# A change to a kernel

A Trainium2 kernel in raw Bass. Each change is traced through the code before it is run; then its result is given, and at the end why.

## The inputs

From the reference program:

~~~python
kernel_name = 'mk_seq_preln_d1_jaxref_r8_daf3a8'
~~~

The reference program's inputs, by name, type and shape:

~~~text
L0_attn_x: float32 [1, 2048, 256]
L0_attn_global_tokens: float32 [1, 16, 256]
L0_attn_ln_scale: float32 [256]
L0_attn_ln_bias: float32 [256]
L0_attn_Wq: float32 [256, 256]
L0_attn_Wk: float32 [256, 256]
L0_attn_Wv: float32 [256, 256]
L0_attn_Wo: float32 [256, 256]
L0_ffn_gate_w: float32 [64, 256]
L0_ffn_w_gate: float32 [64, 176, 256]
L0_ffn_w_up: float32 [64, 176, 256]
L0_ffn_w_down: float32 [64, 256, 176]
L0_ffn_sh_gate: float32 [352, 256]
L0_ffn_sh_up: float32 [352, 256]
L0_ffn_sh_down: float32 [256, 352]
~~~

## The kernel

This version passes the check below. Parts that the changes do not touch are left out, as marked.

~~~python
from contextlib import ExitStack
import concourse.bass as bass
from concourse import mybir
F32 = mybir.dt.float32
BF16 = mybir.dt.bfloat16
I32 = mybir.dt.int32
U32 = mybir.dt.uint32
ALU = mybir.AluOpType
ACT = mybir.ActivationFunctionType
AX = mybir.AxisListType
P = 128
T, D = 2048, 256
NT = T // P
DC = D // P
H, HD, G, WIN = 16, 16, 16, 32
BLK = 64
NB = P // BLK
WK = WIN + BLK
NK = WK + G
RG = 4
NJ = H // RG
HV = HD + 1
EX, TOPK, F, FS = 64, 6, 176, 352
CAP = 2 * ((T * TOPK + EX - 1) // EX)
MAIN = 256
TPE = CAP // P
# ... lines 27 to 33 stand in the diff
BIG = 1 << 15
UN = 4
SG = 512
class Step:
    def __init__(self, off, i=None, coef=0):
        self.off, self.i, self.coef = off, i, coef
    def __add__(self, n):
        return Step(self.off + n, self.i, self.coef)
    def __sub__(self, n):
        return self + -n
    def times(self, per, n=0):
        const = per * self.off + n
        return const if self.i is None else self.i * (per * self.coef) + const
    def turn(self, per, n=0, ring=UN):
        const = per * (self.off // ring) + n
        return const if self.i is None else self.i * (per * self.coef // ring) + const
    @property
    def slot(self):
        return self.off % UN
    @property
    def odd(self):
        return self.off % 2
# ... lines 56 to 64 stand in the diff
        def sem(name):
            return ctx.enter_context(nc.semaphore(name))
        def sem2(name, n=2):
            return [sem(f"{name}{j}") for j in range(n)]
        PS = ctx.enter_context(nc.psum_tensor("PS", [P, 8, 512], F32))
        passed = sem("passed")
        def hold(e, sm, value):
            e.wait_ge(sm, value)
            if not isinstance(value, int):
                e.sem_inc(passed, 1)
        ident = sb("ident", [P, P])
        tri = sb("tri", [P, P], BF16)
        ones = sb("ones", [P, P], BF16)
# ... lines 78 to 86 stand in the diff
        gate_s = sb("gate_s", [P, DC, EX])
# ... lines 88 to 95 stand in the diff
        mv1 = sb("mv1", [P, NT, 2])
        mv2 = sb("mv2", [P, NT, 2])
        rstd1 = sb("rstd1", [P, NT])
# ... lines 99 to 112 left out
        SM = sb("SM", [P, 2, H, NK])
# ... lines 114 to 116 left out
        AO = sb("AO", [P, 2, D])
        AOT = sb("AOT", [P, 2, DC, P])
        X1 = sb("X1", [P, NT, D])
        XR = sb("XR", [P, 2, ROW])
# ... lines 121 to 130 left out
        hot = sb("hot", [P, TOPK, EX])
        hotp = sb("hotp", [P, TOPK, EX])
        M = sb("M", [P, EX], BF16)
        Macc = sb("Macc", [P, EX], BF16)
        place = sb("place", [P, EX])
# ... lines 136 to 151 stand in the diff
        XET = sb("XET", [P, 2, DC, MAIN])
        hit = sb("hit", [P, 2, TOPK])
        wsel = sb("wsel", [P, UN, 2])
        lost = sb("lost", [P, 2])
        dest = sb("dest", [P, UN, 2], I32)
# ... lines 157 to 168 stand in the diff
        dve_b, dve_c, dve_d = sem("dve_b"), sem("dve_c"), sem("dve_d")
        pool_d = sem("pool_d")
        norm_ready = sem("norm_ready")
# ... lines 172 to 176 left out
        vw_loaded = sem2("vw_loaded")
        s_done, s_read = sem("s_done"), sem("s_read")
        max_ready, exp_ready = sem("max_ready"), sem("exp_ready")
        pt_done, pt_evac, pv_done = sem("pt_done"), sem("pt_evac"), sem("pv_done")
        ao_ready = sem("ao_ready")
        aot_done, aot_evac = sem("aot_done"), sem("aot_evac")
# ... lines 183 to 197 stand in the diff
        dve_e = sem("dve_e")
        et_done, et_evac = sem("et_done"), sem("et_evac")
        gu_done, gt_done = sem("gu_done"), sem("gt_done")
# ... lines 201 to 208 stand in the diff
        AOT_ps = PS[:, 4, 0:D].rearrange("p (c q) -> p c q", c=DC)
        X2T_ps = PS[:, 4, D:2 * D].rearrange("p (c q) -> p c q", c=DC)
        XT_ps = PS[:, 5, 0:D].rearrange("p (c q) -> p c q", c=DC)
        V_ps = PS[:, 5, D:2 * D]
        O_ps = PS[:, 5, 0:H * HV].rearrange("p (h v) -> p h v", h=H)
        WO_ps = PS[:, 6, 0:D]
# ... lines 215 to 227 left out
        def in_flight(engine, step):
            for j in range(UN):
                step(Step(j))
            with engine.Fori(0, EX // UN - 2) as i:
                for j in range(UN):
                    step(Step(UN + j, i, UN))
            for j in range(UN):
                step(Step(EX - UN + j))
        def has(e):
            return e.i is not None or 0 <= e.off < EX
        def has_a(s):
            return s.i is not None or s.off < NT
        def has_b(s):
            return s.i is not None or 1 <= s.off <= NT
        def has_c(s):
            return s.i is not None or 2 <= s.off <= NT + 1
# ... lines 244 to 250 stand in the diff
        ctx.enter_context(nc.allow_low_precision(reason="whole numbers up to 16"))
        block = ctx.enter_context(nc.Block())
        @block.sync
        def _(sp):
            for q in range(4):
                n = NT // 4
                sp.dma_start(X1[:, q * n:(q + 1) * n, :], x[q * n * P:(q + 1) * n * P, :].rearrange("(t p) d -> p t d", p=P))\
                  .then_inc(x_loaded[q], 16)
            chunk = "(c p) n -> p c n"
            sp.dma_start(lns[:, 0, :], ln_s).then_inc(w_loaded, 16)
            sp.dma_start(lns[:, 1, :], ln_b).then_inc(w_loaded, 16)
# ... lines 262 to 275 stand in the diff
                if has_a(s):
                    hold(sp, v_evac, s.times(1, 1))
                    if not s.first(2):
                        hold(sp, pv_done, s.times(RG, -RG))
                    sp.dma_start(VW[WIN:WK, s.odd, 0], VS[0:BLK, s.odd]).then_inc(vw_loaded[s.odd], 16)
# ... lines 281 to 316 stand in the diff
            pe.wait_ge(init_done, 1)
            for c in range(DC):
                for d in range(DC):
                    pe.matmul(PS[:, 6, c * G:(c + 1) * G], wk_s[:, d, c * P:(c + 1) * P], gT[:, d, :],
                              start=(d == 0), stop=(d == DC - 1))
            for d in range(DC):
                mm = pe.matmul(PS[WK:NK, 7, 0:D], gT[:, d, :], wv_s[:, d, :], start=(d == 0), stop=(d == DC - 1),
                               tile_position=(0, WK))
            mm.then_inc(glob_done, 1)
            def scores(b):
# ... lines 327 to 329 left out
                for half in range(2):
                    for c in range(DC):
                        for k in range(NB):
                            for g in (2 * half, 2 * half + 1):
                                r = slice(32 * g, 32 * g + 32)
                                mm = pe.matmul(S_ps[:, g, NB * c + k, :],
                                               QT[r, b.odd, c, k].rearrange("p e q -> p (e q)"),
                                               KW[r, b.odd, c, k, :], start=True, stop=True)
                    mm.then_inc(s_done, 1)
            def step(s):
# ... lines 340 to 342 left out
                if has_c(s):
                    pe.wait_ge(ao_ready, c.times(1, 1))
                    for k in range(DC):
                        mm = pe.transpose(AOT_ps[:, k, :], AO[:, c.odd, k * P:(k + 1) * P], ident[:, :])
                if has_d(s):
                    pe.wait_ge(x2_ready, d.times(1, 1))
                    for k in range(DC):
                        mm = pe.transpose(X2T_ps[:, k, :], XR[:, d.odd, k * P:(k + 1) * P], ident[:, :])
                if has_c(s) or has_d(s):
                    mm.then_inc(aot_done, 1)
                if has_a(s):
# ... lines 354 to 358 left out
                    for k in range(DC):
                        mm = pe.transpose(XT_ps[:, k, :], XN[:, a.odd, k * P:(k + 1) * P], ident[:, :])
                    mm.then_inc(xt_done, 1)
                if has_c(s):
# ... lines 363 to 365 left out
                    for k in range(DC):
                        mm = pe.matmul(WO_ps, AOT[:, c.odd, k, :], wo_s[:, k, :], start=(k == 0), stop=(k == DC - 1))
                    mm.then_inc(wo_done, 1)
                if has_a(s):
# ... lines 370 to 372 left out
                    for ps, w in ((Q_ps, wq_s), (K_ps, wk_s)):
                        for k in range(DC):
                            for m in range(DC):
                                mm = pe.matmul(ps[:, k, :], w[:, m, k * P:(k + 1) * P], xnT[:, a.odd, m, :],
                                               start=(m == 0), stop=(m == DC - 1))
                    mm.then_inc(qk_done, 1)
                    for m in range(DC):
                        mm = pe.matmul(V_ps, xnT[:, a.odd, m, :], wv_s[:, m, :], start=(m == 0), stop=(m == DC - 1))
                    mm.then_inc(v_done, 1)
                if has_d(s):
# ... lines 383 to 387 left out
                    for k in range(DC):
                        mm = pe.matmul(gate_ps, X2T[:, d.odd, k, :], gate_s[:, k, :], start=(k == 0), stop=(k == DC - 1))
                    mm.then_inc(gate_done, 1)
                if has_b(s):
                    def transposes(n):
                        pe.wait_ge(exp_ready, b.times(RG, 1 + n))
                        for k in range(NJ):
                            mm = pe.transpose(PT_ps[:, n, k, :], SM[:, b.odd, NJ * n + k, :], ident[:, :])
                        mm.then_inc(pt_done, 1)
                    def values(n):
                        pe.wait_ge(pt_evac, b.times(RG, n + 1))
                        if n == 0:
                            lo = 48 * (b.off // 2) + 48 - (0 if b.odd else 16)
                            pe.wait_ge(vw_loaded[b.odd], lo if b.i is None else b.i * 48 + lo)
                            pe.wait_ge(v_evac, min(b.off + 2, NT) if b.i is None else b.times(1, 2))
                        for k in range(DC):
                            for e in range(2):
                                h = 8 * k + 2 * n + e
                                for q in range(NB):
                                    mm = pe.matmul(O_ps[q * BLK:(q + 1) * BLK, h, :],
                                                   PT[0:NK, n % 2, NB * k + q, e * BLK:(e + 1) * BLK],
                                                   VW[0:NK, b.odd, q, h, :], start=True, stop=True)
                        mm.then_inc(pv_done, 1)
# ... lines 411 to 423 left out
            def shared(g):
                for f in range(3):
# ... lines 426 to 432 left out
                    for u, w in enumerate((shg_s, shu_s)):
                        for d in range(DC):
                            mm = pe.matmul(PS[0:fw, 2 * par + u, :], w[:, d, f * P:f * P + fw],
                                           X2all[:, d, bass.ds(g.times(SG), SG)], start=(d == 0), stop=(d == DC - 1))
                    mm.then_inc(sh_done, 1)
                pe.wait_ge(sh_mul, g.times(3, 3))
                for t in range(SG // P):
                    if not (g.first() and t < 2):
                        pe.wait_ge(sh_add, g.times(SG // P, t - 1))
                    for f in range(3):
                        fw = min(P, FS - f * P)
                        mm = pe.matmul(PS[:, 4 + t % 2, 0:D], SH[0:fw, f, t * P:(t + 1) * P], shd_s[0:fw, f, :],
                                       start=(f == 0), stop=(f == 2))
# ... lines 446 to 464 stand in the diff
                        for d in range(DC):
                            mm = pe.transpose(PS[:, e.odd, d * MAIN + t * P:d * MAIN + (t + 1) * P],
                                              XG[:, e.slot, t, d * P:(d + 1) * P], ident[:, :])
                    mm.then_inc(et_done, 1)
                def hidden(e):
                    j, q = e.slot, e.odd
                    pe.wait_ge(ew_loaded[j], e.turn(48, 48 + base * 48 // UN))
# ... lines 472 to 474 left out
                    for u in range(2):
                        for d in range(DC):
                            mm = pe.matmul(PS[:, 2 + q, u * MAIN:u * MAIN + n], W1[:, j, d, u * P:(u + 1) * P],
                                           XET[:, q, d, 0:n], start=(d == 0), stop=(d == DC - 1))
                    mm.then_inc(gu_done, 1)
                    for d in range(DC):
                        mm = pe.matmul(PS[0:W1C - 2 * P, TAIL[q], 0:n], W1[:, j, d, 2 * P:W1C], XET[:, q, d, 0:n],
                                       start=(d == 0), stop=(d == DC - 1))
                    mm.then_inc(gt_done, 1)
                def down(e):
                    j, q = e.slot, e.odd
                    pe.wait_ge(h_ready, e.times(2, 2 * base + 2))
                    if base or not e.first(2):
                        pe.wait_ge(y_ready, e.times(1, base - 1))
# ... lines 489 to 496 stand in the diff
                        hidden(e + 1)
                    if has(e + 2):
                        rows_t(e + 2)
                    down(e)
                rows_t(Step(0))
                rows_t(Step(1))
                hidden(Step(0))
                in_flight(pe, step)
# ... lines 505 to 518 stand in the diff
            gk = PS[:, 6, 0:DC * G].rearrange("p (c g) -> p c g", c=DC)
            for t in range(2):
                for k in range(NB):
                    act.copy(KW[:, t, :, k, WK:NK], gk)
                    a = act.copy(VW[WK:NK, t, k, :, 0:HD], PS[WK:NK, 7, 0:D].rearrange("p (h v) -> p h v", h=H))
# ... lines 524 to 536 left out
            def step(s):
# ... lines 538 to 545 left out
                if has_d(s):
                    act.wait_ge(aot_done, d.times(1, 2))
                    act.copy(X2T[:, d.odd], X2T_ps)
                    act.copy(X2all[:, :, bass.ds(d.times(P), P)], X2T_ps).then_inc(x2t_evac, 1)
# ... lines 550 to 561 left out
                if has_a(s):
# ... lines 563 to 575 left out
                    if not s.first(2):
                        p = a - 1
                        lo = 48 * (p.off // 2) + 48 - (0 if p.odd else 16)
                        act.wait_ge(vw_loaded[p.odd], lo if p.i is None else p.i * 48 + lo)
# ... lines 580 to 601 left out
            def shared(g):
                for f in range(3):
# ... lines 604 to 607 left out
                    act.activation(SS[0:fw, f % 2, :], PS[0:fw, 2 * (f % 2), :], ACT.Silu).then_inc(sh_silu, 1)
# ... lines 609 to 611 left out
            act.wait_ge(cmax_ready, 1)
            most = act.value_load(cmax[0:1, 0:1], min_val=0, max_val=T)
            def experts(base, nt):
                n = nt * P
                def silus(e):
                    q = e.odd
                    act.wait_ge(gu_done, e.times(1, base + 1))
                    if base or not e.first(2):
                        act.wait_ge(h_ready, e.times(2, 2 * base - 2))
                    act.activation(SL[:, q, 0, 0:n], PS[:, 2 + q, 0:n], ACT.Silu).then_inc(silu_ready, 1)
                    act.wait_ge(gt_done, e.times(1, base + 1))
                    act.activation(SL[0:FT, q, 1, 0:n], PS[0:FT, TAIL[q], 0:n], ACT.Silu).then_inc(silu_ready, 1)
                def weighted(e):
                    act.wait_ge(dn_done, e.times(1, base + 1))
                    act.wait_ge(idx_ready, e.times(1, base + 1))
                    if base or not e.first(UN):
                        act.wait_ge(y_stored[e.slot], e.turn(16 * nt, base // UN * 32))
                    for t in range(nt):
                        i = act.mul(YE[:, e.slot, t, :], PS[:, 5 + e.odd, t * D:(t + 1) * D], wsel[:, e.slot, t:t + 1])
                    i.then_inc(y_ready, 1)
                def step(e):
                    if has(e + 1):
                        silus(e + 1)
                    weighted(e)
                silus(Step(0))
                in_flight(act, step)
            experts(0, MAIN // P)
            with act.If(most > MAIN):
                experts(EX, TPE - MAIN // P)
                act.wait_ge(cmax_ready, 1)
            with act.Else():
# ... lines 643 to 648 stand in the diff
            dve.memset(Macc[:, :], 0.0)
            dve.memset(XR[:, :, :], 0.0)
            dve.memset(ones[:, :], 1.0).then_inc(dconst, 1)
            dve.wait_ge(init_done, 1)
            dve.tensor_reduce(parity[:, :], ident[:, :].rearrange("p (b e d) -> p e b d", e=2, d=HD), AX.XY, ALU.add)\
               .then_inc(dconst, 1)
            dve.wait_ge(dconst, 2)
            class Chain:
                def __init__(self, sem, s, per, base=0):
                    self.sem, self.s, self.per, self.n, self.base = sem, s, per, 0, base
                def __call__(self, ins, held=False):
# ... lines 660 to 662 left out
                    if held:
                        hold(dve, self.sem, value)
# ... lines 665 to 680 left out
            for t in range(NT):
                if t % (NT // 4) == 0:
                    dve.wait_ge(x_loaded[t // (NT // 4)], 16)
                dve.bn_stats(stats[:, t, :], X1[:, t, :]).then_inc(stat1, 1)
# ... lines 685 to 735 left out
            def signal(ins, sm, s):
                ins.then_inc(sm, 1)
                dve.wait_ge(sm, s.times(1, 1))
            def step(s):
# ... lines 740 to 746 left out
                if has_c(s):
                    xr = XR[:, c.odd, :]
                    dve.wait_ge(wo_done, c.times(1, 1))
                    dve.wait_ge(res_ready, 4)
                    x1 = X1[:, bass.ds(c.times(1), 1), :].rearrange("p t d -> p (t d)")
# ... lines 752 to 758 stand in the diff
                    xr = XR[:, d.odd, :]
                    dve.wait_ge(gate_done, d.times(1, 1))
                    signal(dve.tensor_reduce(gmax[:, :], gate_ps, AX.X, ALU.max, negate=True), gmax_ready, d)
# ... lines 762 to 770 left out
                    ld(dve.tensor_scalar(slotf[:, d.odd, :], idx, float(CAP), -float(BIG * (CAP - 1)), ALU.mult, ALU.add))
                    ld(dve.tensor_tensor(hot[:, :, :], iota_e[:, :].unsqueeze(1).broadcast_to([P, TOPK, EX]),
                                         idx.unsqueeze(2).broadcast_to([P, TOPK, EX]), ALU.is_equal))
                    signal(dve.tensor_reduce(M[:, :], hot[:, :, :].rearrange("p k e -> p e k"), AX.X, ALU.add),
                           m_ready, d)
                    ld(dve.tensor_reduce(wsum[:, :], top[:, 0:TOPK], AX.X, ALU.add))
# ... lines 777 to 783 stand in the diff
                    if not b.first(2):
                        dve.wait_ge(aot_done, b.times(1, -1))
                    lb(dve.reciprocal(rden[:, :], O_ps[:, :, HD]))
                    signal(dve.tensor_tensor(AO[:, b.odd, :].rearrange("p (h v) -> p h v", h=H), O_ps[:, :, 0:HD],
                                             rden[:, :].unsqueeze(2).broadcast_to([P, H, HD]), ALU.mult), ao_ready, b)
# ... lines 789 to 793 left out
            dve.tensor_reduce(cmaxf[:, :], cnt_ps, AX.X, ALU.max).then_inc(dconst, 1)
            dve.wait_ge(dconst, 3)
            dve.tensor_copy(cmax[:, :], cmaxf[:, :]).then_inc(cmax_ready, 1)
            def shared(g):
                for f in range(3):
                    fw = min(P, FS - f * P)
                    dve.wait_ge(sh_silu, g.times(3, f + 1))
                    if not g.first() and f == 0:
                        dve.wait_ge(shd_done, g.times(SG // P))
                    dve.tensor_tensor(SH[0:fw, f, :], SS[0:fw, f % 2, :], PS[0:fw, 2 * (f % 2) + 1, :],
                                      ALU.mult).then_inc(sh_mul, 1)
                for t in range(SG // P):
                    dve.wait_ge(shd_done, g.times(SG // P, t + 1))
# ... lines 807 to 819 stand in the diff
                n = nt * P
# ... lines 821 to 827 stand in the diff
                    token = XG[:, j, 0:nt, META + 2 * TOPK]
                    hh = hit[:, 0:nt, :]
# ... lines 830 to 838 stand in the diff
                    if base or not e.first(2):
                        dve.wait_ge(gt_done, e.times(1, base - 1))
                    dve.tensor_copy(XET[:, e.odd, :, 0:n],
                                    PS[:, e.odd, :].rearrange("p (c n) -> p c n", c=DC)[:, :, 0:n]).then_inc(et_evac, 1)
                def products(e):
                    q = e.odd
                    dve.wait_ge(silu_ready, e.times(2, 2 * base + 1))
                    if base or not e.first(2):
                        dve.wait_ge(dn_done, e.times(1, base - 1))
                    dve.tensor_tensor(HE[:, q, 0, 0:n], SL[:, q, 0, 0:n], PS[:, 2 + q, MAIN:MAIN + n], ALU.mult)\
                       .then_inc(h_ready, 1)
                    dve.wait_ge(silu_ready, e.times(2, 2 * base + 2))
                    dve.tensor_tensor(HE[0:FT, q, 1, 0:n], SL[0:FT, q, 1, 0:n], PS[64:64 + FT, TAIL[q], 0:n], ALU.mult)\
                       .then_inc(h_ready, 1)
                def step(e):
                    if has(e + 1):
                        products(e + 1)
                    if has(e + 2):
                        rows_t(e + 2)
                    if has(e + 1):
                        choices(e + 1)
                rows_t(Step(0))
                rows_t(Step(1))
                choices(Step(0))
                products(Step(0))
                in_flight(dve, step)
# ... lines 865 to 873 stand in the diff
            def link(ins):
                count[0] += 1
                ins.then_inc(cst, 1)
                pool.wait_ge(cst, count[0])
            link(pool.memset(ident[:, :], 0.0))
            link(pool.affine_select(out=ident[:, :], in_=ident[:, :], compare_op=ALU.not_equal, fill=1.0, base=0,
                                    pattern=[[-1, P]], channel_multiplier=1))
            link(pool.memset(tri[:, :], 1.0))
            link(pool.affine_select(out=tri[:, :], in_=tri[:, :], compare_op=ALU.is_gt, fill=0.0, base=0,
                                    pattern=[[1, P]], channel_multiplier=-1))
            link(pool.memset(mask[:, :, :, :], 0.0))
            for e in range(2):
                for t in range(2):
                    for k in range(NB):
                        mk = mask[e * BLK:(e + 1) * BLK, t, k, 0:WK]
                        link(pool.affine_select(out=mk, in_=mk, compare_op=ALU.is_gt, fill=NEG, base=0,
                                                pattern=[[1, WK]], channel_multiplier=-1))
# ... lines 891 to 906 stand in the diff
                pool.tensor_tensor(X1[:, q * n:(q + 1) * n, :], X1[:, q * n:(q + 1) * n, :], XA[:, q * n:(q + 1) * n, :],
                                   ALU.add).then_inc(res_ready, 1)
# ... lines 909 to 915 left out
            def step(s):
                if has_d(s):
                    d = s - 3
                    hold(pool, pos_evac, d.times(1, 1))
                    lp = PoolChain(d)
                    lp(pool.tensor_tensor(hotp[:, :, :], hot[:, :, :],
                                          place[:, :].unsqueeze(1).broadcast_to([P, TOPK, EX]), ALU.mult))
                    lp(pool.tensor_tensor(Macc[:, :], Macc[:, :], M[:, :], ALU.add))
                    w = EX // 2
                    while w:
                        lp(pool.tensor_tensor(hotp[:, :, 0:w], hotp[:, :, 0:w], hotp[:, :, w:2 * w], ALU.add))
                        w //= 2
# ... lines 928 to 996 stand in the diff
    from concourse import mybir as _mybir
    from concourse.bass_utils import run_bass_kernel_spmd as _run
# ... lines 999 to 1001 left out
    w1 = _np.zeros((EX, D, W1C), wg.dtype)
# ... lines 1003 to 1025 left out
~~~

## The check

Each version is built for the chip and then run in the instruction-level simulator with its race detector on. The run must end, and the outputs must be finite and agree with the reference within bounds. A version can fail by a data race, a semaphore race, a deadlock, NaN or inf, wrong values, a read of memory that it has not written, or a refusal by the build. The simulator fills memory that was never written with NaN and refuses most reads of bytes that still belong to an earlier tile.

## Change 1, to the kernel above

~~~diff
--- before.py
+++ after.py
@@ -27,7 +27,8 @@
 FT = F - P
 W1C = 2 * P + 64 + FT
 META = D
-ROW = 280
+ROW = 272
+ZW = 2176
 LN_EPS = 1e-5
 SM_SCALE = float(HD) ** -0.5
 NEG = -1e30
@@ -56,9 +57,9 @@
     def first(self, n=1):
         return self.i is None and self.off < n
 def build(nc, x, glob, ln_s, ln_b, wq, wk, wv, wo, gate, w1, w2, shg, shu, shd, out):
-    table = nc.dram_tensor("slot_table", (EX * CAP, 1), I32, kind="Internal").ap()
-    rows = nc.dram_tensor("token_rows", (T + 1, ROW), F32, kind="Internal").ap()
-    acc = nc.dram_tensor("acc", (T + CAP, D), F32, kind="Internal").ap()
+    rows = nc.dram_tensor("expert_rows", (EX * CAP, ROW), F32, kind="Internal").ap()
+    acc_a = nc.dram_tensor("acc_a", (T + CAP, D), F32, kind="Internal").ap()
+    acc_b = nc.dram_tensor("acc_b", (T + CAP, D), F32, kind="Internal").ap()
     with ExitStack() as ctx:
         def sb(name, shape, dt=F32):
             return ctx.enter_context(nc.sbuf_tensor(name, shape, dt))
@@ -78,9 +79,8 @@
         mask = sb("mask", [P, 2, NB, NK])
         parity = sb("parity", [P, 2])
         iota_e = sb("iota_e", [P, EX])
-        token_f = sb("token_f", [P, NT])
+        token1 = sb("token1", [P, NT])
         spare1 = sb("spare1", [P, TPE])
-        token_id = sb("token_id", [P, NT], I32)
         lns = sb("lns", [P, 2, DC])
         gT = sb("gT", [P, DC, G])
         wq_s, wk_s, wv_s, wo_s = (sb(n, [P, DC, D]) for n in ("wq_s", "wk_s", "wv_s", "wo_s"))
@@ -88,8 +88,6 @@
         shg_s = sb("shg_s", [P, DC, FS])
         shu_s = sb("shu_s", [P, DC, FS])
         shd_s = sb("shd_s", [P, 3, D])
-        init_i = sb("init_i", [P, EX * CAP // P], I32)
-        init_row = sb("init_row", [1, ROW])
         XA = sb("XA", [P, NT, D])
         XN = sb("XN", [P, 2, D])
         stats = sb("stats", [P, NT, 6])
@@ -136,16 +134,10 @@
         over = sb("over", [P, TOPK])
         slotf = sb("slotf", [P, 2, TOPK])
         slot = sb("slot", [P, 2, TOPK], I32)
-        tid = sb("tid", [P, 2], I32)
         cmaxf = sb("cmaxf", [P, 1])
         cmax = sb("cmax", [P, 1], I32)
         SS = sb("SS", [P, 2, SG])
         SH = sb("SH", [P, 3, SG])
-        NTAB = EX * TPE // 2
-        tabi = sb("tabi", [NTAB, 2, P], I32)
-        tabf = sb("tabf", [NTAB, 2, P])
-        tabT = sb("tabT", [P, EX, TPE])
-        gidx = sb("gidx", [P, UN, 2], I32)
         W1 = sb("W1", [P, UN, DC, W1C])
         W2 = sb("W2", [P, UN, 2, D])
         XG = sb("XG", [P, UN, 2, ROW])
@@ -157,12 +149,12 @@
         SL = sb("SL", [P, 2, 2, MAIN])
         HE = sb("HE", [P, 2, 2, MAIN])
         YE = sb("YE", [P, UN, 2, D])
-        zero = sb("zero", [P, TPE, D])
+        zero = sb("zero", [P, ZW])
         w_loaded = sem("w_loaded")
         sh_loaded = sem("sh_loaded")
         init_done = sem("init_done")
         dconst = sem("dconst")
-        table_init = sem("table_init")
+        zero_ready, rows_zeroed = sem("zero_ready"), sem2("rows_zeroed", TPE)
         glob_done, glob_evac = sem("glob_done"), sem("glob_evac")
         x_loaded = sem2("x_loaded", 4)
         dve_0 = sem("dve_0")
@@ -183,15 +175,14 @@
         wo_done, x1_ready, x2_ready = sem("wo_done"), sem("x1_ready"), sem("x2_ready")
         x2t_evac = sem("x2t_evac")
         gate_done, gmax_ready, gexp_ready = sem("gate_done"), sem("gmax_ready"), sem("gexp_ready")
-        row_ready, row_stored = sem("row_ready"), sem2("row_stored")
+        row_ready = sem("row_ready")
         m_ready, pos_done, pos_evac = sem("m_ready"), sem("pos_done"), sem("pos_evac")
         slot_ready, slot_stored = sem("slot_ready"), sem2("slot_stored")
         cnt_done, cmax_ready = sem("cnt_done"), sem("cmax_ready")
         routed = sem("routed")
         sh_done, sh_silu, sh_mul = sem("sh_done"), sem("sh_silu"), sem("sh_mul")
         shd_done, sh_add = sem("shd_done"), sem("sh_add")
-        tab_loaded, tab_f, tab_t, tab_ready = sem("tab_loaded"), sem("tab_f"), sem("tab_t"), sem("tab_ready")
-        acc_ready = sem("acc_ready")
+        a_ready, b_ready = sem("a_ready"), sem("b_ready")
         ew_loaded = sem2("ew_loaded", UN)
         idx_ready = sem("idx_ready")
         xg_loaded = sem2("xg_loaded", UN)
@@ -201,8 +192,8 @@
         silu_ready, h_ready = sem("silu_ready"), sem("h_ready")
         dn_done, y_ready = sem("dn_done"), sem("y_ready")
         y_stored = sem2("y_stored", UN)
-        all_added, out_stored = sem("all_added"), sem("out_stored")
-        cst, idx_free = sem("cst"), sem("idx_free")
+        out_stored = sem("out_stored")
+        cst = sem("cst")
         S_ps = PS[:, 0:4, 0:NJ * NK].rearrange("p g (j k) -> p g j k", j=NJ)
         SM_v = SM[:, :, :, :].rearrange("p t (g j) k -> p t g j k", g=RG)
         PT_ps = PS[0:NK, 0:4, :].rearrange("p g (j q) -> p g j q", j=NJ)
@@ -244,7 +235,7 @@
         def has_d(s):
             return s.i is not None or s.off >= 3
         TAIL = (4, 7)
-        NP = 12
+        NP = 11
         NW = 8
         PEEL = 6
         NBS, NC, ND, NE = 3, 12, 11, 3
@@ -262,14 +253,15 @@
             for dst, src in ((wq_s, wq), (wk_s, wk), (wv_s, wv), (gT, glob), (wo_s, wo), (gate_s, gate)):
                 sp.dma_start(dst[:, :, :], src.rearrange(chunk, p=P)).then_inc(w_loaded, 16)
             sp.dma_start(shg_s[:, :, :], shg.rearrange(chunk, p=P)).then_inc(sh_loaded, 16)
-            sp.wait_ge(init_done, 1)
-            sp.dma_start(table.rearrange("(p n) o -> p (n o)", p=P), init_i[:, :]).then_inc(table_init, 16)
-            sp.dma_start(rows[T:T + 1, :], init_row[:, :]).then_inc(table_init, 16)
-            sp.dma_start(acc[T:T + CAP, :].rearrange("(t p) d -> p t d", p=P), zero[:, :, :]).then_inc(acc_ready, 16)
             def weights(e, j):
                 sp.dma_start(W1[:, j], w1[bass.ds(e, 1)].rearrange("e p c n -> p (e c) n")).then_inc(ew_loaded[j], 16)
                 sp.dma_start(W2[:, j, 0, :], w2[bass.ds(e, 1), 0:P].rearrange("e p n -> p (e n)")).then_inc(ew_loaded[j], 16)
                 sp.dma_start(W2[0:FT, j, 1, :], w2[bass.ds(e, 1), P:F].rearrange("e p n -> p (e n)")).then_inc(ew_loaded[j], 16)
+            slots = rows.rearrange("(e t p) r -> e p t r", t=TPE, p=P)
+            def expert_rows(e, j, first, nt):
+                sp.dma_start(XG[:, j, 0:nt, :], slots[bass.ds(e, 1), :, first:first + nt, :].rearrange("e p t r -> p (e t) r"))\
+                  .then_inc(xg_loaded[j], 16)
+            sp.wait_ge(dconst, 1)
             for j in range(UN):
                 weights(j, j)
             def step(s):
@@ -281,36 +273,40 @@
                     sp.dma_start(VW[0:WK, s.odd, 1], VS[BLK - WIN:P, s.odd]).then_inc(vw_loaded[s.odd], 16)
                     if not s.first():
                         sp.dma_start(VW[0:WIN, s.odd, 0], VS[P - WIN:P, 1 - s.odd]).then_inc(vw_loaded[s.odd], 16)
-                if has_d(s):
-                    d = s - 3
-                    hold(sp, row_ready, d.times(1, 1))
-                    sp.dma_start(rows[bass.ds(d.times(P), P), :], XR[:, d.odd, :]).then_inc(row_stored[d.odd], 16)
             steps(sp, step)
+            n0 = MAIN // P
             sp.wait_ge(routed, 1)
-            sp.dma_start(tabi[:, :, :], table.rearrange("(c r s) o -> r c (s o)", c=2, s=P)).then_inc(tab_loaded, 16)
+            for j in range(UN):
+                expert_rows(j, j, 0, n0)
             for g in range(T // SG):
                 n = SG // P
                 sp.wait_ge(sh_add, n * (g + 1))
-                sp.dma_start(acc[g * SG:(g + 1) * SG, :].rearrange("(t p) d -> p t d", p=P),
-                             X1[:, g * n:(g + 1) * n, :]).then_inc(acc_ready, 16)
+                sp.dma_start(acc_b[g * SG:(g + 1) * SG, :].rearrange("(t p) d -> p t d", p=P),
+                             X1[:, g * n:(g + 1) * n, :]).then_inc(b_ready, 16)
             sp.wait_ge(cmax_ready, 1)
             most = sp.value_load(cmax[0:1, 0:1], min_val=0, max_val=T)
             with sp.Fori(0, EX // UN - 1) as i:
                 for j in range(UN):
+                    hold(sp, et_done, i * UN + (j + 1))
+                    hold(sp, idx_ready, i * UN + (j + 1))
+                    expert_rows(i * UN + (j + UN), j, 0, n0)
                     hold(sp, dn_done, i * UN + (j + 1))
                     weights(i * UN + (j + UN), j)
             with sp.If(most > MAIN):
                 with sp.Fori(0, EX // UN) as i:
                     for j in range(UN):
+                        hold(sp, idx_ready, i * UN + (EX - UN + j + 1))
                         hold(sp, dn_done, i * UN + (EX - UN + j + 1))
+                        expert_rows(i * UN + j, j, n0, TPE - n0)
                         weights(i * UN + j, j)
                 sp.wait_ge(ew_loaded[0], 48)
             with sp.Else():
                 sp.wait_ge(ew_loaded[0], 48)
-            sp.wait_ge(all_added, 1)
-            sp.dma_start(out.rearrange("(q r) d -> q (r d)", q=P), acc[0:T, :].rearrange("(q r) d -> q (r d)", q=P))\
+            sp.wait_ge(y_stored[1], 16 * n0 * EX // UN)
+            sp.wait_ge(y_stored[3], 16 * n0 * (EX // UN - 1))
+            sp.dma_start(out.rearrange("(q r) d -> q (r d)", q=P), acc_b[0:T, :].rearrange("(q r) d -> q (r d)", q=P))\
               .then_inc(out_stored, 16)
-            sp.wait_ge(out_stored, 16)
+            sp.wait_ge(out_stored, 32)
         @block.tensor
         def _(pe):
             pe.wait_ge(w_loaded, 16 * NW)
@@ -446,19 +442,14 @@
                     mm.then_inc(shd_done, 1)
             pe.wait_ge(cmax_ready, 1)
             shared(Step(0))
-            pe.wait_ge(tab_f, 1)
-            for k in range(2):
-                mm = pe.transpose(PS[:, 6, k * NTAB:(k + 1) * NTAB], tabf[:, k, :], ident[0:NTAB, 0:NTAB])
-            mm.then_inc(tab_t, 1)
             with pe.Fori(0, T // SG - 1) as i:
                 shared(Step(1, i, 1))
-            pe.wait_ge(tab_ready, 1)
             pe.wait_ge(sh_add, NT)
             most = pe.value_load(cmax[0:1, 0:1], min_val=0, max_val=T)
             def experts(base, nt):
                 n = nt * P
                 def rows_t(e):
-                    pe.wait_ge(xg_loaded[e.slot], e.turn(16 * nt, 16 * nt + base * 32 // UN))
+                    pe.wait_ge(xg_loaded[e.slot], e.turn(16, 16 + base * 16 // UN))
                     if base or not e.first(2):
                         pe.wait_ge(et_evac, e.times(1, base - 1))
                     for t in range(nt):
@@ -489,8 +480,8 @@
                     for t in range(nt):
                         pe.matmul(PS[:, 5 + q, t * D:(t + 1) * D], HE[:, q, 0, t * P:(t + 1) * P], W2[:, j, 0, :],
                                   start=True, stop=False)
-                        mm = pe.matmul(PS[:, 5 + q, t * D:(t + 1) * D], HE[0:FT, q, 1, t * P:(t + 1) * P],
-                                       W2[0:FT, j, 1, :], start=False, stop=True)
+                        mm = pe.matmul(PS[:, 5 + q, t * D:(t + 1) * D], HE[:, q, 1, t * P:(t + 1) * P],
+                                       W2[:, j, 1, :], start=False, stop=True)
                     mm.then_inc(dn_done, 1)
                 def step(e):
                     if has(e + 1):
@@ -505,14 +496,28 @@
             experts(0, MAIN // P)
             with pe.If(most > MAIN):
                 experts(EX, TPE - MAIN // P)
-                pe.wait_ge(tab_ready, 1)
+                pe.wait_ge(cmax_ready, 1)
             with pe.Else():
-                pe.wait_ge(tab_ready, 1)
+                pe.wait_ge(cmax_ready, 1)
         @block.scalar
         def _(act):
             act.dma_start(shu_s[:, :, :], shu.rearrange("(c p) n -> p c n", p=P)).then_inc(sh_loaded, 16)
             act.dma_start(shd_s[:, 0:2, :], shd[0:2 * P, :].rearrange("(c p) n -> p c n", p=P)).then_inc(sh_loaded, 16)
             act.dma_start(shd_s[0:FS - 2 * P, 2, :], shd[2 * P:FS, :]).then_inc(sh_loaded, 16)
+            act.wait_ge(zero_ready, 1)
+            for q in range(4):
+                act.wait_ge(x_loaded[q], 16)
+            halves = rows.rearrange("(e t h r) w -> t h e (r w)", t=TPE, h=2, r=P // 2)
+            for t in range(TPE):
+                for h in range(2):
+                    act.dma_start(halves[t, h].rearrange("e (n w) -> e n w", w=ZW),
+                                  zero[h * EX:(h + 1) * EX, :].unsqueeze(1).broadcast_to([EX, P // 2 * ROW // ZW, ZW]))\
+                       .then_inc(rows_zeroed[t], 16)
+            na = (T + CAP) // P * D // 4
+            act.dma_start(acc_a.rearrange("(p n) d -> p (n d)", p=P).rearrange("p (n w) -> p n w", w=na),
+                          zero[:, 0:na].unsqueeze(1).broadcast_to([P, 4, na])).then_inc(a_ready, 16)
+            act.dma_start(acc_b[T:T + CAP, :].rearrange("(p n) d -> p (n d)", p=P), zero[:, 0:CAP // P * D])\
+               .then_inc(b_ready, 16)
             act.wait_ge(w_loaded, 16 * NW)
             act.wait_ge(dconst, 2)
             act.wait_ge(glob_done, 1)
@@ -643,6 +648,9 @@
                 act.wait_ge(cmax_ready, 1)
         @block.vector
         def _(dve):
+            dve.memset(zero[:, :], 0.0).then_inc(zero_ready, 1)
+            dve.memset(HE[:, :, 1, :], 0.0)
+            dve.memset(W2[:, :, 1, :], 0.0)
             dve.memset(VS[:, :, :, HD:HV], 1.0)
             dve.memset(VW[:, :, :, :, :], 1.0)
             dve.memset(KW[:, :, :, :, :], 0.0)
@@ -752,7 +760,7 @@
                     dve.tensor_tensor(x1, WO_ps, x1, ALU.add).then_inc(x1_ready, 1)
                     hold(dve, x1_ready, c.times(1, 1))
                     if not c.first(2):
-                        hold(dve, row_stored[c.odd], c.turn(16, ring=2))
+                        hold(dve, slot_stored[c.odd], c.turn(96, ring=2))
                     signal(layernorm(lc, xr[:, 0:D], x1), x2_ready, c)
                     lc.end()
                 if has_d(s):
@@ -777,7 +785,7 @@
                     ld(dve.tensor_scalar(wsum[:, :], wsum[:, :], 1e-20, None, ALU.add))
                     ld(dve.reciprocal(winv[:, :], wsum[:, :]))
                     ld(dve.tensor_scalar(wts, top[:, 0:TOPK], winv[:, 0:1], None, ALU.mult))
-                    signal(dve.tensor_copy(xr[:, META + 2 * TOPK:META + 2 * TOPK + 1], token_f[:, bass.ds(d.times(1), 1)]),
+                    signal(dve.tensor_copy(xr[:, META + 2 * TOPK:META + 2 * TOPK + 1], token1[:, bass.ds(d.times(1), 1)]),
                            row_ready, d)
                 if has_b(s):
                     dve.wait_ge(pv_done, b.times(RG, RG))
@@ -807,13 +815,8 @@
                     x1 = X1[:, bass.ds(g.times(SG // P, t), 1), :].rearrange("p t d -> p (t d)")
                     dve.tensor_tensor(x1, PS[:, 4 + t % 2, 0:D], x1, ALU.add).then_inc(sh_add, 1)
             shared(Step(0))
-            dve.wait_ge(tab_loaded, 16)
-            dve.tensor_copy(tabf[:, :, :], tabi[:, :, :]).then_inc(tab_f, 1)
-            dve.wait_ge(tab_t, 1)
-            dve.tensor_copy(tabT[:, :, :].rearrange("p e t -> p (e t)"), PS[:, 6, 0:2 * NTAB]).then_inc(tab_ready, 1)
             with dve.Fori(0, T // SG - 1) as i:
                 shared(Step(1, i, 1))
-            dve.wait_ge(tab_ready, 1)
             dve.wait_ge(sh_add, NT)
             most = dve.value_load(cmax[0:1, 0:1], min_val=0, max_val=T)
             def experts(base, nt, first):
@@ -821,7 +824,7 @@
                 def choices(e):
                     j = e.slot
                     link = Chain(dve_e, e, NE, base * NE)
-                    dve.wait_ge(xg_loaded[j], e.turn(16 * nt, 16 * nt + base // UN * 32))
+                    dve.wait_ge(xg_loaded[j], e.turn(16, 16 + base // UN * 16))
                     if base or not e.first(UN):
                         dve.wait_ge(y_stored[j], e.turn(16 * nt, base // UN * 32))
                     idx, wts = (XG[:, j, 0:nt, META + k * TOPK:META + (k + 1) * TOPK] for k in range(2))
@@ -830,9 +833,10 @@
                     link(dve.scalar_tensor_tensor(out=hh, in0=idx, scalar=iota_e[:, bass.ds(e.times(1), 1)], in1=wts,
                                                   op0=ALU.is_equal, op1=ALU.mult))
                     link(dve.tensor_reduce(wsel[:, j, 0:nt], hh, AX.X, ALU.add))
-                    link(dve.scalar_tensor_tensor(out=lost[:, 0:nt], in0=token, scalar=-1.0, in1=spare1[:, first:first + nt],
+                    link(dve.scalar_tensor_tensor(out=lost[:, 0:nt], in0=token, scalar=0.0, in1=spare1[:, first:first + nt],
                                                   op0=ALU.is_equal, op1=ALU.mult))
-                    dve.tensor_tensor(dest[:, j, 0:nt], lost[:, 0:nt], token, ALU.add).then_inc(idx_ready, 1)
+                    dve.scalar_tensor_tensor(out=dest[:, j, 0:nt], in0=lost[:, 0:nt], scalar=-1.0, in1=token,
+                                             op0=ALU.add, op1=ALU.add).then_inc(idx_ready, 1)
                     link.end()
                 def rows_t(e):
                     dve.wait_ge(et_done, e.times(1, base + 1))
@@ -865,9 +869,9 @@
             experts(0, MAIN // P, 0)
             with dve.If(most > MAIN):
                 experts(EX, TPE - MAIN // P, MAIN // P)
-                dve.wait_ge(tab_ready, 1)
+                dve.wait_ge(cmax_ready, 1)
             with dve.Else():
-                dve.wait_ge(tab_ready, 1)
+                dve.wait_ge(cmax_ready, 1)
         @block.gpsimd
         def _(pool):
             count = [0]
@@ -891,16 +895,12 @@
                         link(pool.affine_select(out=mk, in_=mk, compare_op=ALU.is_ge, fill=NEG, base=WIN,
                                                 pattern=[[-1, WK]], channel_multiplier=1))
             link(pool.memset(mask[:, 0, 0, 0:WIN], NEG))
-            link(pool.iota(token_id[:, :], pattern=[[P, NT]], base=0, channel_multiplier=1))
             link(pool.iota(iota_e[:, :], pattern=[[1, EX]], base=0, channel_multiplier=0,
                            allow_small_or_imprecise_dtypes=True))
-            link(pool.iota(token_f[:, :], pattern=[[P, NT]], base=0, channel_multiplier=1,
+            link(pool.iota(token1[:, :], pattern=[[P, NT]], base=1, channel_multiplier=1,
                            allow_small_or_imprecise_dtypes=True))
-            link(pool.iota(spare1[:, :], pattern=[[P, TPE]], base=T + 1, channel_multiplier=1,
-                           allow_small_or_imprecise_dtypes=True))
-            link(pool.memset(init_i[:, :], T))
-            link(pool.memset(zero[:, :, :], 0.0))
-            pool.memset(init_row[:, :], -1.0).then_inc(init_done, 1)
+            pool.iota(spare1[:, :], pattern=[[P, TPE]], base=T + 1, channel_multiplier=1,
+                      allow_small_or_imprecise_dtypes=True).then_inc(init_done, 1)
             for q in range(4):
                 n = NT // 4
                 pool.wait_ge(xa_ready, n * (q + 1))
@@ -928,69 +928,62 @@
                     pos = hotp[:, :, 0]
                     lp(pool.tensor_scalar(over[:, :], pos, float(BIG), float(BIG * (CAP - 1)), ALU.mult, ALU.max))
                     lp(pool.tensor_tensor(over[:, :], over[:, :], pos, ALU.add))
+                    lp(pool.tensor_tensor(over[:, :], over[:, :], slotf[:, d.odd, :], ALU.add))
                     if not d.first(2):
                         hold(pool, slot_stored[d.odd], d.turn(96, ring=2))
-                    lp(pool.tensor_copy(tid[:, d.odd:d.odd + 1], token_id[:, bass.ds(d.times(1), 1)]))
-                    lp(pool.tensor_tensor(over[:, :], over[:, :], slotf[:, d.odd, :], ALU.add))
                     pool.tensor_copy(slot[:, d.odd, :], over[:, :]).then_inc(slot_ready, 1)
                     hold(pool, slot_ready, d.times(1, 1))
                     assert lp.n == NP
+                    if d.first(TPE):
+                        pool.wait_ge(rows_zeroed[d.off], 32)
+                    hold(pool, row_ready, d.times(1, 1))
                     for k in range(TOPK):
-                        pool.indirect_dma_start(table, bass.IndirectOffsetOnAxis(ap=slot[:, d.odd, k:k + 1], axis=0),
-                                                tid[:, d.odd:d.odd + 1], None, bounds_check=EX * CAP - 1,
+                        pool.indirect_dma_start(rows, bass.IndirectOffsetOnAxis(ap=slot[:, d.odd, k:k + 1], axis=0),
+                                                XR[:, d.odd, :], None, bounds_check=EX * CAP - 1,
                                                 oob_is_err=False).then_inc(slot_stored[d.odd], 16)
-            pool.wait_ge(table_init, 32)
             steps(pool, step)
             for t in range(2):
                 pool.wait_ge(slot_stored[t], 96 * NT // 2)
-                pool.wait_ge(row_stored[t], 16 * NT // 2)
             pool.sem_inc(routed, 1)
-            pool.wait_ge(tab_ready, 1)
+            pool.wait_ge(cmax_ready, 1)
             most = pool.value_load(cmax[0:1, 0:1], min_val=0, max_val=T)
-            def experts(base, nt, first):
-                def gather(e):
-                    if base or not e.first(UN):
-                        hold(pool, et_done, e.times(1, base + 1 - UN))
-                        hold(pool, idx_ready, e.times(1, base + 1 - UN))
-                    pool.tensor_copy(gidx[:, e.slot, 0:nt],
-                                     tabT[:, bass.ds(e.times(1), 1), first:first + nt].rearrange("p e t -> p (e t)"))\
-                        .then_inc(idx_free, 1)
-                    hold(pool, idx_free, e.times(1, base + 1))
-                    for t in range(nt):
-                        pool.indirect_dma_start(XG[:, e.slot, t, :], None, rows,
-                                                bass.IndirectOffsetOnAxis(ap=gidx[:, e.slot, t:t + 1], axis=0),
-                                                bounds_check=T, oob_is_err=False).then_inc(xg_loaded[e.slot], 16)
-                def scatter(e):
-                    hold(pool, y_ready, e.times(1, base + 1))
-                    hold(pool, idx_ready, e.times(1, base + 1))
-                    if not e.first():
-                        before = e - 1
-                        hold(pool, y_stored[before.slot], before.turn(16 * nt, 16 * nt + base // UN * 32))
-                    for t in range(nt):
-                        pool.indirect_dma_start(acc, bass.IndirectOffsetOnAxis(ap=dest[:, e.slot, t:t + 1], axis=0),
-                                                YE[:, e.slot, t, :], None, bounds_check=T + CAP - 1, oob_is_err=True,
-                                                compute_op=ALU.add).then_inc(y_stored[e.slot], 16)
-                def step(e):
-                    if e.i is not None or e.off + UN < EX:
-                        gather(e + UN)
-                    if not base and e.first():
-                        pool.wait_ge(acc_ready, 16 * (1 + T // SG))
-                    scatter(e)
-                for j in range(UN):
-                    gather(Step(j))
-                in_flight(pool, step)
+            def added(e, target, nt, base):
+                for t in range(nt):
+                    pool.indirect_dma_start(target, bass.IndirectOffsetOnAxis(ap=dest[:, e.slot, t:t + 1], axis=0),
+                                            YE[:, e.slot, t, :], None, bounds_check=T + CAP - 1, oob_is_err=True,
+                                            compute_op=ALU.add).then_inc(y_stored[e.slot], 16)
+            def main(e):
+                hold(pool, y_ready, e.times(1, 1))
+                hold(pool, idx_ready, e.times(1, 1))
+                last = e.i is None and e.off == EX - 1
+                if not e.first(2):
+                    before = e - 1 if last else e - 2
+                    hold(pool, y_stored[before.slot], before.turn(16 * n0, 16 * n0))
+                added(e, acc_b if e.odd and not last else acc_a, n0, 0)
+            def rest(e):
+                hold(pool, y_ready, e.times(1, EX + 1))
+                hold(pool, idx_ready, e.times(1, EX + 1))
+                if not e.first():
+                    before = e - 1
+                    hold(pool, y_stored[before.slot], before.turn(16 * n1, 16 * n1 + 16 * n0 * EX // UN))
+                added(e, acc_a, n1, EX)
             n0 = MAIN // P
-            experts(0, n0, 0)
+            n1 = TPE - n0
+            pool.wait_ge(a_ready, 16)
+            pool.wait_ge(b_ready, 16 * (1 + T // SG))
+            in_flight(pool, main)
             for j in range(UN):
                 pool.wait_ge(y_stored[j], 16 * n0 * EX // UN)
             with pool.If(most > MAIN):
-                n1 = TPE - n0
-                experts(EX, n1, n0)
+                in_flight(pool, rest)
                 for j in range(UN):
                     pool.wait_ge(y_stored[j], 16 * (n0 + n1) * EX // UN)
-                pool.sem_inc(all_added, 1)
+                pool.wait_ge(out_stored, 16)
             with pool.Else():
-                pool.sem_inc(all_added, 1)
+                pool.wait_ge(out_stored, 16)
+            pool.dma_start(out.rearrange("(q r) d -> q (r d)", r=8), acc_a[0:T, :].rearrange("(q r) d -> q (r d)", r=8),
+                           accum_op=ALU.add).then_inc(out_stored, 16)
+            pool.wait_ge(out_stored, 32)
 def kernel(**inputs):
     import numpy as _np
     import concourse.bacc as _bacc
~~~

### Trace

1. Hunks in order.
- ROW 280→272, ZW=2176. `table` and the single `acc` go; `rows` becomes [24576,272], with `acc_a` and `acc_b` of [2432,256].
- SBUF: `token_id`, `init_i`, `init_row`, `tid`, `tabi`, `tabf`, `tabT` and `gidx` go; `token1` replaces `token_f`; `zero` becomes [P,2176].
- Semaphores: `table_init`, `row_stored`, `tab_*`, `acc_ready`, `all_added` and `idx_free` go; `zero_ready`, `rows_zeroed`×3, `a_ready` and `b_ready` come. NP 12→11.
- SP: initial stores go; wait on `dconst`; `expert_rows` loads XG; the output starts from `acc_b`.
- PE: table transposes go; `xg_loaded` counts change; `down` contracts all 128 rows.
- ACT: zero-fill DMAs. DVE: three memsets, a `slot_stored` wait, `token1`, a new `dest` formula.
- Pool: scatter of whole XR rows, two accumulators, a final accumulating DMA.

2. Space. `zero` grows by 1408×4 = 5632 B. Removed: 768 (`init_i`), 1120 (`init_row`), 64+8 (`token_id`, `tid`), 1024+1024 (`tabi`, `tabf`), 768 (`tabT`), 32 (`gidx`), 256 (XG), 64 (XR), in all 5128 B. Growth is 504 B per partition. Several declarations are left out, so no total is formed. Ten semaphores go and six come.

3. Zero-fill shapes. CAP=384, TPE=3. `halves[t, h]` is [64, 64×272=17408], and 17408/2176 = 8 equals `P // 2 * ROW // ZW`. The source is `zero[h*64:(h+1)*64]` broadcast to [64,8,2176], and a source may repeat. For `acc_a`, 2432/128×256 = 4864 and na = 1216, four repeats. `acc_b[T:T+CAP]` takes 768 columns. All of `zero` is written by `dve.memset(zero[:, :], 0.0).then_inc(zero_ready, 1)`, and ACT waits for it first.

4. Can a scatter reach a block not yet zeroed? Pool waits `rows_zeroed[d.off], 32` only for tiles 0, 1, 2. A token picks an expert once, so tile d gives positions below 128(d+1), in block d or lower. Tile 0 touches block 0, tile 1 blocks 0–1, and tile 2 completes the set. PEEL=6 puts s=3,4,5 in unrolled steps, so `d.off` is a plain integer. Two DMAs feed each semaphore and 32 is their full total. SP's reads follow `routed`, after all `slot_stored` totals. Positions order these accesses; a detector that took each indirect write as the whole tensor would see more, but the addresses themselves are disjoint.

5. Pool chain count: hotp, Macc, six halvings (32 to 1), then tensor_scalar and two adds make 11, so `assert lp.n == NP` holds. `slot` is written after the hold on `slot_stored`, so in-flight offsets are safe.

6. XR reuse. XR is now the scatter source. DVE waits `slot_stored[c.odd], c.turn(96, ring=2)`: c=2 gives 96, tile 0's six DMAs; c=15 gives 672 on the odd semaphore, tiles 1 to 13, seven of them. Pool waits `row_ready`, DVE's last write for the tile, preceded by links that each wait. Columns 269–271 come from the XR memset.
Is there a cycle? DVE step s waits for pool's tile s-4, in pool step s-1, fed by `row_ready` of DVE step s-1 and `pos_evac`. The position matmul and its evacuation are left out; nothing printed makes them depend on DVE step s. On the printed lines there is no cycle.

7. Padding rows. HE[48:128, q, 1] and W2[48:128, j, 1] are now read by PE. DVE memsets both first, and `ones`' memset raises `dconst`; SP waits `dconst, 1` before the weights, which write only W2[0:48]. VectorE is strict FIFO by the Trainium skill, so the parity reduce, the second increment, cannot come first. PE waits `h_ready`, from later DVE instructions. Zeros times zeros add nothing.

8. XG loads. First trip: experts 0–3 after `routed`, `xg_loaded[j]`=16. Loop i=0,j=0: expert 4 into slot 0 after `et_done`≥1 and `idx_ready`≥1, both readers of XG. Middle i=7,j=2: expert 34 after 31. Last i=14,j=3: expert 63 after 60. PE wants `e.turn(16,16)`: expert 4 wants 32, expert 63 wants 256. In the rest the extra is 64×16/4=256, so its first wants 272. SP's rest loop at i=0,j=0 waits for 61 in `idx_ready` and `dn_done`, which covers expert 60. One DMA per slot is in flight.
The view `e p t r -> p (e t) r` merges a size-1 e, and both sides are [128,nt,272].

9. Deadlock among experts? PE step e calls `rows_t(e+2)`, which needs SP's load after `idx_ready` of expert e-2 and, earlier on SP, `dn_done` of e-3. DVE does `choices(e-2)` in step e-3, waiting on `y_stored` of e-6. All point backward. Expert 0's `choices` needs only the initial load. The waits fall to earlier experts at every trip.

10. Dest values. A filled row holds token+1: lost=0, dest=token. An empty row holds 0: dest = spare1-1 = T+p+128t, within T..T+383. Its idx is 0 and its weight 0, so even for expert 0 the weight sum is 0, and zero input gives finite zero. Dest rows within one DMA are distinct, as the skill's DMA page demands of indirect scatters.

11. Overlapping accumulates. Even experts go to `acc_a`, odd to `acc_b`, each waiting for e-2: e=2 waits `y_stored[0]`≥32; e=4 waits `y_stored[2]`≥32; loop e=33 waits `y_stored[3]`≥256, expert 31, the eighth on that slot. Expert 63 goes to `acc_a` after 62. The two DMAs of one expert hit different tokens and different spare rows. The start waits `a_ready` 16 and `b_ready` 80 = one ACT plus four SP stores, the full total. The rest waits e-1 with 16(r+1)+512. The chains close every read-modify-write.

12. Could SP copy `acc_b` too early? It waits `y_stored[1]`≥512 (expert 61) and `y_stored[3]`≥480 (expert 59). Could 63 supply part of the 480? Pool holds 59's completion before issuing 61, so 59 is complete before 63 is issued. The rest never writes `acc_b`.

13. Final add. Pool waits all `y_stored` totals, then `out_stored, 16`, which only SP's DMA can reach, then issues `accum_op=ALU.add` from GpSimd, where the skill's DMA page places accumulation. r=8 gives runs of 2048 elements, equal to the page's CCE maximum. SP and pool each wait for 32. SP's copy depends on nothing pool does afterward.

14. Removed waits. SP's `init_done` wait went with the stores from pool-written tiles. The `tab_ready` waits of pool and of the If and Else arms become `cmax_ready`, which guards pool's `value_load`; the two before `wait_ge(sh_add, NT)` go. `spare1` is the last iota and raises `init_done`; `token1` is linked before it; DVE waits for `init_done`.

15. Weighing: no fault was followed to a failure. The riskiest new access is the whole-row scatter from XR into partly zeroed `rows`; it is closed by `pool.wait_ge(rows_zeroed[d.off], 32)` with the position bound, and on the source side by `slot_stored[c.odd], c.turn(96, ring=2)`. What remains is the left-out position evacuation and the detector's treatment of indirect writes. The forecast is a pass.

Verdict before the run: it passes the check (chance of passing: 86 in 100).

### Result

The version was refused by the build.

~~~text
AssertionError: dma_start(accum_op=add): each DMA descriptor would accumulate 16384 source elements, over the DGE compute engine's limit of 2048 (NEURON_ISA_TPB_DMA_MAX_CCE_ELEMENT); on TRN2 such a descriptor aborts, hangs or returns wrong sums. Pass max_dma_last_dim=8192 (bytes) or smaller to split the rows.
  line 1016, in kernel: build(nc, *args)
  line 875, in build: @block.gpsimd
  line 984, in _: pool.dma_start(out.rearrange("(q r) d -> q (r d)", r=8), acc_a[0:T, :].rearrange("(q r) d -> q (r d)", r=8),
~~~

## Trying a fix

The message counts 16384 source elements in each descriptor of the final `accum_op=ALU.add` transfer, against a limit of 2048. The `r=8` view gives rows of 8*256 = 2048 elements, but each row of `out` and `acc_a[0:T, :]` begins where the last ends. The builder likely joins them and cuts at 64 KiB: 65536/4 = 16384, the message's count. Change 1 set this off by adding an accumulating DMA with no cap on its descriptors. The repair has to cap a descriptor at 2048*4 = 8192 bytes. A different `r` leaves both sides contiguous, so the limit belongs on this DMA, as the message directs. The other accumulates, in `added`, move rows of 256 elements, and SP's copy from `acc_b` accumulates nothing.

~~~diff
--- before.py
+++ after.py
@@ -983,5 +983,5 @@
                 pool.wait_ge(out_stored, 16)
             pool.dma_start(out.rearrange("(q r) d -> q (r d)", r=8), acc_a[0:T, :].rearrange("(q r) d -> q (r d)", r=8),
-                           accum_op=ALU.add).then_inc(out_stored, 16)
+                           accum_op=ALU.add, max_dma_last_dim=8192).then_inc(out_stored, 16)
             pool.wait_ge(out_stored, 32)
 def kernel(**inputs):
~~~

A cap of 8192 bytes gives exactly 2048 fp32 elements, which the message accepts, and 524288/2048 = 256 pieces cover the output once. Semaphore totals stay at 16 per DMA, so both waits for 32 hold. The new risk is small. The larger one is a fault that the refusal hid, since no version with the row scatter, the zero fill and the two accumulators has run yet. A pass is likely. Chance of passing: 84 in 100.

The patched version stopped with an error in the simulator.

~~~text
RuntimeError: Attempt to update semaphore #190 out_stored in software dma but it must start at 0 and instead its value is 16
~~~

### A second try, on top of the first

The first fault is gone: the build now accepts the final add, and another fault that the refusal hid shows in the simulator. The message says that `out_stored` holds 16 when a software DMA first updates it, where it must start at 0. SP's copy from `acc_b` raises `out_stored` to 16, pool waits for that 16, and then its `accum_op=ALU.add` DMA, issued from GpSimd, increments the same semaphore. Change 1 put both DMAs on it with the wait for 32. The final add needs a semaphore that only pool's DMA raises. SP's copy can keep `out_stored`, which still orders the two, so each engine waits for 16 on its own DMA. The other semaphores that pool's printed DMAs raise, `slot_stored` and `y_stored`, have no printed DMA of another engine on them.

~~~diff
--- before.py
+++ after.py
@@ -193,5 +193,5 @@
         dn_done, y_ready = sem("dn_done"), sem("y_ready")
         y_stored = sem2("y_stored", UN)
-        out_stored = sem("out_stored")
+        out_stored, out_added = sem("out_stored"), sem("out_added")
         cst = sem("cst")
         S_ps = PS[:, 0:4, 0:NJ * NK].rearrange("p g (j k) -> p g j k", j=NJ)
@@ -307,5 +307,5 @@
             sp.dma_start(out.rearrange("(q r) d -> q (r d)", q=P), acc_b[0:T, :].rearrange("(q r) d -> q (r d)", q=P))\
               .then_inc(out_stored, 16)
-            sp.wait_ge(out_stored, 32)
+            sp.wait_ge(out_stored, 16)
         @block.tensor
         def _(pe):
@@ -983,6 +983,6 @@
                 pool.wait_ge(out_stored, 16)
             pool.dma_start(out.rearrange("(q r) d -> q (r d)", r=8), acc_a[0:T, :].rearrange("(q r) d -> q (r d)", r=8),
-                           accum_op=ALU.add, max_dma_last_dim=8192).then_inc(out_stored, 16)
-            pool.wait_ge(out_stored, 32)
+                           accum_op=ALU.add, max_dma_last_dim=8192).then_inc(out_added, 16)
+            pool.wait_ge(out_added, 16)
 def kernel(**inputs):
     import numpy as _np
~~~

`out_added` is 0 when pool's DMA first raises it, and `out_stored` is raised by SP's copy alone, so both final waits reach exactly 16. Pool still waits for the copy before it adds. One semaphore more stays below the count before change 1, which gave up ten and took six. The simulator had reached the last DMA before it stopped, so the sums and that DMA remain open, and a pass is likely. Chance of passing: 91 in 100.

The patched version passed the check.

The run confirms that the capped add and its own semaphore `out_added` both pass the check; the patched version was not run on a chip. The patch cures both faults. It gives up nothing of the change: SP's copy and pool's add keep their order through `out_stored`. The cap and the semaphore passed together; the first run tested the cap without the semaphore and ended before the add completed.

## Why change 1 failed

Two rules decide the case. A descriptor of an accumulating DMA may hold at most 2048 elements, and a view whose rows abut does not by itself cap it at a row. A semaphore that a software DMA raises must be 0 at its first use; the Trainium skill's DMA page asks for one dedicated semaphore. Before the change, the accumulates were indirect ones with rows of 256 elements, and SP's output copy alone raised `out_stored`.

On a chip. The build refuses this version, so no program exists and nothing reaches a chip.

The trace in hindsight. Step 13 went wrong twice. It found the right line and limit in "r=8 gives runs of 2048 elements, equal to the page's CCE maximum", but assumed that one row of the view is one descriptor. The row step equals the row length on both sides, and the printed call carries nothing that fixes the descriptor length. That contiguity should have kept the step open.

The same step counted `out_stored` to 32 over SP's copy and pool's add. It checked the totals and the order, but not the value that the semaphore holds when the software DMA first raises it. Its own words, that pool waits for `out_stored, 16` and then issues the add, show that this value is 16.

Step 15 ranked the row scatter as the riskiest access and left the only accumulating `pool.dma_start` off its list. The recounts of steps 2, 5, 6, 8 and 11 agree with the code, and the patched version, which keeps those lines, passed.

To carry over. When a change adds an accumulating DMA between contiguous DRAM tensors, check that each of its descriptors holds at most 2048 elements; a rearranged view whose rows abut does not ensure this, while a cap on the call does. Check also that a semaphore raised by DMAs issued from GpSimd is still 0 when the first of them raises it, so that no other engine's DMA has raised it before; several of these DMAs may share it, as `slot_stored` and `y_stored` show.
